# A change to a kernel

A Trainium2 kernel in raw Bass. Each change is traced through the code before it is run; then its result is given, and at the end why.

## The inputs

From the reference program:

~~~python
kernel_name = 'mk_recurrent_d2_jaxref_r8_5e4010'
~~~

The reference program's inputs, by name, type and shape:

~~~text
L0_attn_inputs: float32 [8, 1024, 128]
L0_attn_ln1_scale: float32 [128]
L0_attn_ln1_bias: float32 [128]
L0_attn_Wq: float32 [128, 16, 8]
L0_attn_bq: float32 [16, 8]
L0_attn_Wk: float32 [128, 16, 8]
L0_attn_bk: float32 [16, 8]
L0_attn_Wv: float32 [128, 16, 8]
L0_attn_bv: float32 [16, 8]
L0_attn_Wo: float32 [16, 8, 128]
L0_attn_bo: float32 [128]
L0_attn_ln2_scale: float32 [128]
L0_attn_ln2_bias: float32 [128]
L0_attn_W1: float32 [128, 512]
L0_attn_b1: float32 [512]
L0_attn_W2: float32 [512, 128]
L0_attn_b2: float32 [128]
L0_ffn_ln_gamma: float32 [128]
L0_ffn_ln_beta: float32 [128]
L0_ffn_abel_w: float32 [128, 128]
L0_ffn_abel_b: float32 [128]
L0_ffn_moe_gate_w: float32 [128, 8]
L0_ffn_moe_gate_b: float32 [8]
L0_ffn_ew1: float32 [8, 128, 256]
L0_ffn_eb1: float32 [8, 256]
L0_ffn_ew2: float32 [8, 256, 128]
L0_ffn_eb2: float32 [8, 128]
L0_ffn_gens: float32 [3, 128, 128]
L0_ffn_gc_w: float32 [256, 1]
L0_ffn_gc_b: float32 [1]
L1_attn_nu_log: float32 [32]
L1_attn_theta_log: float32 [32]
L1_attn_B_re: float32 [32, 128]
L1_attn_B_im: float32 [32, 128]
L1_attn_C_re: float32 [128, 32]
L1_attn_C_im: float32 [128, 32]
L1_attn_D_mat: float32 [128, 128]
L1_attn_W1: float32 [128, 512]
L1_attn_W2: float32 [512, 128]
L1_attn_res_logit: float32 []
L1_ffn_gate_w: float32 [128, 8]
L1_ffn_gate_b: float32 [8]
L1_ffn_rw1: float32 [8, 128, 256]
L1_ffn_rb1: float32 [8, 256]
L1_ffn_rw2: float32 [8, 128, 256]
L1_ffn_rb2: float32 [8, 256]
L1_ffn_rw3: float32 [8, 256, 128]
L1_ffn_rb3: float32 [8, 128]
L1_ffn_sw1: float32 [2, 128, 256]
L1_ffn_sb1: float32 [2, 256]
L1_ffn_sw2: float32 [2, 128, 256]
L1_ffn_sb2: float32 [2, 256]
L1_ffn_sw3: float32 [2, 256, 128]
L1_ffn_sb3: float32 [2, 128]
~~~

## The kernel

This version passes the check below. Parts that the changes do not touch are left out, as marked.

~~~python
from contextlib import ExitStack
import numpy as np
import concourse.bass as bass
from concourse import mybir
F32 = mybir.dt.float32
F32R = mybir.dt.float32r
I32 = mybir.dt.int32
ALU = mybir.AluOpType
ACT = mybir.ActivationFunctionType
AX = mybir.AxisListType
P = 128
B, S, D = 8, 1024, 128
T = S // P
C = 512
NC = S // C
TC = C // P
E = 8
NS = 2
HC = 2
MC = 4
KEPS = 0.001
N_STATE = 32
MAGIC = 12582912.0
HALF_PI_TURNS = 0.25
HIDDEN = []
for _c in range(NC):
    HIDDEN += [("E0", _c, e, k) for e in range(E) for k in range(HC)]
    HIDDEN += [("M0", _c, 0, k) for k in range(MC)]
for _c in range(NC):
    HIDDEN += [("E1", _c, e, k) for e in (*range(E, E + NS), *range(E)) for k in range(HC)]
    HIDDEN += [("M1", _c, 0, k) for k in range(MC)]
NH = len(HIDDEN)
RING = 6
SPLIT_RING = 4
LAG = 4
HOOKS = {
    0: ["TN.0"], 1: ["DEN.0"], 2: ["DEH.0"], 5: ["NUM.0"], 6: ["TN.1"], 7: ["O.0"], 8: ["LN2.0"], 9: ["DEN.1"],
    10: ["DEH.1"], 12: ["NUM.1"], 13: ["O.1"], 14: ["TY.0", "LN2.1"], 15: ["TX.0"], 16: ["AB.0"], 17: ["TX.1"],
    18: ["AB.1"], 19: ["EV.0"], 20: ["ROT.0"], 21: ["GT.0"], 22: ["MIX.0"], 23: ["SA.0"], 27: ["PA.0"], 29: ["TP.0"],
    30: ["LN3.0"], 31: ["TY.1"], 35: ["T3.0"], 36: ["GLB.0"], 37: ["RY.0"], 38: ["RZ.0"],
    39: ["EV.1"], 40: ["ROT.1"], 41: ["GT.1"], 42: ["WTB.0", "MIX.1"], 43: ["SA.1"], 46: ["PA.1"], 48: ["TP.1"],
    49: ["LN3.1", "BU.0"], 50: ["FO.0"], 52: ["Y.0", "NL.0"], 53: ["T3.1", "NL.1"], 54: ["GLB.1", "YS.0"], 55: ["RY.1"],
    56: ["RZ.1", "NZ.0"], 57: ["BU.1", "ZA.0"], 59: ["FO.1"], 61: ["Y.1"], 62: ["WTB.1"], 63: ["G1.0"], 64: ["S1.0"],
    65: ["YS.1"], 67: ["SB.0", "TF.0"], 68: ["PB.0", "FS.0"], 69: ["TF.1"], 70: ["TQ.0"], 71: ["GA.0"], 72: ["TA.0"],
    73: ["TA.1"], 74: ["KV.0"], 75: ["RX.0"], 76: ["KV.1"], 77: ["RX.1"], 78: ["KV.2"], 80: ["KV.3"], 82: ["WT.0"],
    84: ["Q.0"], 87: ["G1.1"], 88: ["WT.1", "S1.1", "FS.1"], 89: ["KVA.0"], 91: ["SB.1", "PB.1", "Q.1"], 92: ["TQ.1"],
}
NSLOT = max(max(HOOKS) + 1, NH + LAG)
STAGES = [_s for _j in sorted(HOOKS) for _s in HOOKS[_j]]
EARLY = [_s for _s in STAGES if _s.split(".")[0] in ("NL", "NZ", "ZA", "TA", "TF", "FS", "GA", "RX", "WT", "KV", "KVA", "Q")]
NEXT = [_s for _s in EARLY if _s.split(".")[0] not in ("NL", "NZ", "ZA", "FS", "RX")]
MISC = [_s for _s in STAGES if _s not in EARLY and _s.split(".")[0] not in
        ("LN2", "EV", "MIX", "SA", "PA", "LN3", "RY", "RZ", "DEH", "YS", "G1", "S1", "SB", "PB")]
LAST_STAGE = MISC[-1]
BANKED = [_s for _s in STAGES if _s in NEXT or _s in MISC]
def up_uses(j):
    return 2 if HIDDEN[j][0] == "E1" else 1
UP_OF = [sum(up_uses(k) for k in range(j)) for j in range(NH)]
NUP = UP_OF[-1] + up_uses(NH - 1)
PRODUCTS = [sum(HIDDEN[k][0][0] == "E" and HIDDEN[k][2] < E for k in range(j + 1)) for j in range(NH)]
NPROD = PRODUCTS[-1]
WB_OF, n_wb = {}, 0
for kind, c, e, k in HIDDEN:
    if kind[0] == "E" and e < E and k == 0:
        WB_OF[kind, c, e] = n_wb
        n_wb += 1
ACC = []
for kind, c, e, k in HIDDEN:
    if (kind, c) not in ACC:
        ACC.append((kind, c))
LAST = {kc: max(j for j in range(NH) if HIDDEN[j][:2] == kc) for kc in ACC}
FIRST = {kc: min(j for j in range(NH) if HIDDEN[j][:2] == kc) for kc in ACC}
VECS = {}
_n = 0
for _name, _w in (("ln1s", 1), ("ln1b", 1), ("gam", 1), ("bet", 1), ("ln2s", 1), ("ln2b", 1), ("bq", 1), ("b2", 1),
                  ("abb", 1), ("b1", MC), ("eb1", E * HC), ("rb1", E * HC), ("rb2", E * HC), ("sb1", NS * HC),
                  ("sb2", NS * HC), ("sb3", NS), ("nu", 1), ("theta", 1), ("gc", 2), ("gcb", 1), ("res", 1)):
    VECS[_name] = _n
    _n += _w
NVEC = _n
ROWS = {"bkv": 0, "gb0": 256, "gb1": 264, "bo": 272}
NROW = 400
W0 = {"ab": 0, "w1": 1, "w2": 1 + MC, "e1": 1 + 2 * MC}
NW0 = 1 + 2 * MC + E * HC
W1 = {"w1": NW0, "w2": NW0 + MC, "u1": NW0 + 2 * MC, "u2": NW0 + 2 * MC + (E + NS) * HC}
NW = NW0 + 2 * MC + 2 * (E + NS) * HC
N_SPLIT = {"E0": 0, "E1": 0}
def is_split(kind, e):
    return kind[0] == "M" or e < N_SPLIT[kind]
for _kind, _n in (("E0", E), ("E1", E + NS)):
    for _e in range(N_SPLIT[_kind]):
        W0[_kind, _e] = NW
        NW += HC
W1["bin"], W1["dm"] = NW, NW + 1
NW += 2
DOWN, NDOWN = {}, 0
for _kind, _n in (("E0", E), ("E1", E + NS)):
    for _e in range(N_SPLIT[_kind], _n):
        DOWN[_kind, _e] = NDOWN
        NDOWN += HC
SPLITS = [sum(is_split(HIDDEN[k][0], HIDDEN[k][2]) for k in range(j + 1)) for j in range(NH)]
NSPLIT = SPLITS[-1]
MATS = ["wkv", "wkv_", "wq", "wo", "cin"]
NMAT = len(MATS)
CONST = {"ident": (0, 128), "mask": (128, 128), "fold": (256, 128), "tie": (384, 64), "turn": (448, 1),
         "csign": (449, 1), "isign": (450, 1)}
NCONST = 451
def constants():
    c = np.zeros((P, NCONST), np.float32)
    p = np.arange(P)
    c[:, 0:128] = np.eye(P)
    c[:, 128:256] = (p[:, None] // 8) == (p[None, :] // 8)
    c[:, 256:384] = (p[:, None] % 64) == (p[None, :] % 64)
    e = np.arange(E)
    c[:, 384:448] = (e[None, :] < e[:, None]).astype(np.float32).reshape(1, 64)
    c[:, 448] = np.where(p < 64, HALF_PI_TURNS, 0.0)
    c[:, 449] = np.where(p < 32, 1.0, -1.0)
    c[:, 450] = np.where(p < 96, 1.0, -1.0)
    sel = np.concatenate([np.eye(E, dtype=np.float32)] * 2)
    steps = np.broadcast_to(np.arange(S, dtype=np.float32), (P, S))
    return c, sel, np.ascontiguousarray(steps)
EXPM_TERMS = 9
EXPM_SQUARINGS = 4
EXPM_STEPS = EXPM_TERMS + EXPM_SQUARINGS + 2
N_VECTOR_STEPS, N_VECTOR_EARLY = 24, 11
N_POOL_STEPS, N_POOL_EARLY = 20, 13
class Count:
    def __init__(self, sem, per, start=0):
        self.s, self.per, self.start = sem, per, start
    def at(self, i, k):
        i, ahead = i if isinstance(i, tuple) else (i, 0)
        return i * self.per + (self.start + ahead * self.per + k)
EXP_C = [1.9875691500E-4, 1.3981999507E-3, 8.3334519073E-3, 4.1665795894E-2, 1.6666665459E-1, 5.0000001201E-1]
def parts_of_inverse_two_pi(n):
    two_pi = 2 * 314159265358979323846264338327950288419716939937510582097494
    x = (10 ** 59 << 200) // two_pi
    out = []
    for _ in range(n):
        drop = x.bit_length() - 12
        part = (x >> drop) << drop
        out.append(float(part) * 2.0 ** -200)
        x -= part
    return out
def fused_kernel(nc, x, wpack, wdown, mats, vecs, rows, gates, ebias, gens, consts, sel, steps, out):
    with ExitStack() as ctx:
        def sb(name, shape, dt=F32):
            return ctx.enter_context(nc.sbuf_tensor(name, shape, dt))
        def sem(name, per=0, start=0):
            return Count(ctx.enter_context(nc.semaphore(name)), per, start)
        whi = sb("whi", [P, NW, P], F32R)
        wlo = sb("wlo", [P, NW, P], F32R)
        down = sb("down", [P, NDOWN, P])
        mat = sb("mat", [P, NMAT, P])
        vec = sb("vec", [P, NVEC])
        row = sb("row", [P, NROW])
        gate = sb("gate", [P, 2, E])
        eb = sb("eb", [2 * E, 2, P])
        ebh, ebl = sb("ebh", [2 * E, 2, P], F32R), sb("ebl", [2 * E, 2, P], F32R)
        con = sb("con", [P, NCONST])
        selr = sb("selr", [2 * E, E], F32R)
        rot = sb("rot", [P, P])
        table = sb("table", [P, S])
        x_tm = sb("x_tm", [P, T, D])
        zn = sb("zn", [P, T, D])
        za = sb("za", [P, T, D])
        zb = sb("zb", [P, T, D])
        aT = sb("aT", [P, NC, C])
        fhi = sb("fhi", [P, NC, C], F32R)
        flo = sb("flo", [P, NC, C], F32R)
        nT = sb("nT", [P, NC, C])
        kv = sb("kv", [P, T * 257])
        qT = sb("qT", [P, NC, C])
        sT = sb("sT", [P, NC, C])
        abT = sb("abT", [P, NC, C])
        kvb = sb("kvb", [P, 2, P])
        ghi = sb("ghi", [P, C], F32R)
        glo = sb("glo", [P, C], F32R)
        hid = sb("hid", [P, RING, C])
        hhi = sb("hhi", [P, SPLIT_RING, C], F32R)
        hlo = sb("hlo", [P, SPLIT_RING, C], F32R)
        wT = sb("wT", [2 * E, NC, C], F32R)
        stat = sb("stat", [P, T, 6])
        mv = sb("mv", [P, T, 2])
        va = sb("va", [P, 2, T])
        ra = sb("ra", [P, 2, T])
        rt = sb("rt", [P, 2, T])
        r1 = sb("r1", [P, 1, T])
        lg = sb("lg", [P, T, E])
        lw = sb("lw", [P, T, 2 * E])
        cmp1, cmp2 = (qT[:, 0, h * 256:(h + 1) * 256].rearrange("p (t e j) -> p t e j", e=E, j=E) for h in range(2))
        rank, wt = (qT[:, 1, h * 32:(h + 1) * 32].rearrange("p (t e) -> p t e", e=E) for h in range(2))
        top = qT[:, 1, 64:128].rearrange("p (t n) -> p t n", n=8)
        nmv = sb("nmv", [P, T, 2])
        nva, nra, nrt, nr1 = (sb(n, [P, w, T]) for n, w in (("nva", 2), ("nra", 2), ("nrt", 1), ("nr1", 1)))
        power = sb("power", [P, 1])
        pause = sb("pause", [P, 12])
        sm = sb("sm", [P, 4, T])
        one = sb("one", [P, 80])
        kvt = kv[:].rearrange("p (t n) -> p t n", n=257)
        tmp = [kv[:, q * C:(q + 1) * C] for q in range(4)]
        ident, mask, fold = con[:, 0:128], con[:, 128:256], con[:, 256:384]
        tie = con[:, 384:448].rearrange("p (a e j) -> p a e j", a=1, e=E)
        def flat(t):
            return t[:].rearrange("p a b -> p (a b)")
        def col(name, k=0):
            return vec[:, VECS[name] + k:VECS[name] + k + 1]
        ps = [ctx.enter_context(nc.psum_tensor(f"bank{n}", [P, C], F32)) for n in range(8)]
        acc_bank, wb_bank, up_bank, misc_bank = ps[0], (ps[1], ps[7]), ps[2:6], ps[6]
        ld_down = sem("ld_down")
        ld_con = sem("ld_con")
        ld_w = [sem(f"ld_w{r}") for r in range(2)]
        w_hi, stage_used = sem("w_hi"), sem("stage_used")
        setup_step, expm_ready, expm_product = sem("setup_step"), sem("expm_ready"), sem("expm_product")
        turns_ready, sines_ready = sem("turns_ready"), sem("sines_ready")
        turns_of_lambda, gamma_step, table_ready = sem("turns_of_lambda"), sem("gamma_step"), sem("table_ready")
        setup_done, power_set = sem("setup_done"), sem("power_set")
        x_loaded, stored = sem("x_loaded", 16), sem("stored", 16 * NC)
        z_loaded = sem("z_loaded", 16)
        up_full = sem("up_full", NUP)
        up_read = [sem(f"up_read{b}", NUP // 4) for b in range(4)]
        misc_full, misc_read = sem("misc_full", len(MISC)), sem("misc_read", len(MISC), 1)
        next_full, next_read = sem("next_full", len(NEXT)), sem("next_read", len(NEXT))
        acc_read = sem("acc_read", len(ACC))
        wb_full = sem("wb_full", n_wb)
        hid_prod, hid_hi, hid_lo = sem("hid_prod", NPROD), sem("hid_hi", NSPLIT), sem("hid_lo", NSPLIT)
        hid_used = sem("hid_used", NH)
        vector_step, vector_early = sem("vector_step", N_VECTOR_STEPS), sem("vector_early", N_VECTOR_EARLY)
        pool_step, pool_early = sem("pool_step", N_POOL_STEPS), sem("pool_early", N_POOL_EARLY)
        next_moments, zn_ready, zb_ready, za_ready = (sem(n, 1) for n in ("next_moments", "zn_ready", "zb_ready", "za_ready"))
        f_hi, f_lo = sem("f_hi", NC), sem("f_lo", NC)
        phi_k = sem("phi_k", T // 2)
        margin_ready, margin_tanh = sem("margin_ready", 1), sem("margin_tanh", 1)
        ranked0, ranked1 = sem("ranked0", NC), sem("ranked1", NC)
        weights0_ready, weights1_ready = sem("weights0_ready", NC), sem("weights1_ready", NC)
        moments2, moments3 = sem("moments2", NC), sem("moments3", NC)
        y2_ready, y2_hi, y2_lo = sem("y2_ready", NC), sem("y2_hi", NC), sem("y2_lo", NC)
        ffn_ready, ffn_tanh, g0_ready = sem("ffn_ready", NC), sem("ffn_tanh", NC), sem("g0_ready", NC)
        p0_ready, z3_ready, n3_hi = sem("p0_ready", NC), sem("z3_ready", NC), sem("n3_hi", NC)
        logits_ready, exp_ready = sem("logits_ready", NC), sem("exp_ready", NC)
        v_ready = sem("v_ready", NC)
        y_hi, y_lo, g1_ready, p1_ready = sem("y_hi", NC), sem("y_lo", NC), sem("g1_ready", NC), sem("p1_ready", NC)
        NSTAGE = (NW + 7) // 8
        stage = [flat(hid)[:, h * 1024:(h + 1) * 1024].rearrange("p (m n) -> p m n", n=P) for h in range(2)]
        sel_f = flat(hid)[0:2 * E, 2048:2048 + E]
        steps_, turns, turns_ = flat(x_tm), kv[:, 0:S], kv[:, S:2 * S]
        gen = flat(aT)[:, 0:6 * P].rearrange("p (k n) -> p k n", n=P)
# ... lines 247 to 249 left out
        def read_out(eng, i, name):
            order, read = (NEXT, next_read) if name in NEXT else (MISC, misc_read)
            eng.wait_ge(read.s, read.at(i, order.index(name) + 1))
        def slice_complete(eng, i, j):
            kind, c, e, k = HIDDEN[j]
            n = UP_OF[j] + up_uses(j) - 1
            if kind[0] == "E" and e < E:
                eng.wait_ge(hid_prod.s, hid_prod.at(i, PRODUCTS[j]))
            else:
                eng.wait_ge(up_read[n % 4].s, up_read[n % 4].at(i, n // 4 + 1))
        def acc_in(eng, i, kind, c):
            eng.wait_ge(hid_used.s, hid_used.at(i, LAST[kind, c] + 1))
        def acc_out(eng, i, kind, c):
            eng.wait_ge(acc_read.s, acc_read.at(i, ACC.index((kind, c)) + 1))
        def bank_of(eng, i, name):
            if name in NEXT:
                eng.wait_ge(next_full.s, next_full.at(i, NEXT.index(name) + 1))
                return misc_bank, next_read.s
            eng.wait_ge(misc_full.s, misc_full.at(i, MISC.index(name) + 1))
            return wb_bank[1] if name == LAST_STAGE else misc_bank, misc_read.s
        def mlp_input(kind, c):
            return (ghi[:], glo[:]) if kind[0] == "M" else (fhi[:, c, :], flo[:, c, :])
        block = ctx.enter_context(nc.Block())
        @block.sync
        def _(sp):
# ... lines 275 to 287 left out
            def store(i):
                for c in range(NC):
                    read_out(sp, i, f"TQ.{c}")
                    sp.dma_start(ov[i][:, c * TC:(c + 1) * TC, :], x_tm[:, c * TC:(c + 1) * TC, :]).then_inc(stored.s, 16)
            with sp.Fori(0, B - 1) as i:
                sp.wait_ge(misc_full.s, misc_full.at(i, MISC.index("TX.1") + 1))
                sp.wait_ge(y2_ready.s, y2_ready.at(i, NC))
                sp.dma_start(zn[:], xv[i + 1]).then_inc(z_loaded.s, 16)
# ... lines 296 to 301 left out
        def _(pool):
# ... lines 303 to 305 left out
            def wide(t, n):
                return t.unsqueeze(len(t.shape)).to_broadcast([*t.shape, n])
            def rsqrt(o, a):
                e = power[:]
                for _ in range(len(a.shape) - 2):
                    e = e.unsqueeze(1)
                return g.tensor_tensor(o, a, e.to_broadcast(list(a.shape)), ALU.pow)
            def steps_of(sem_, i):
                done = [0]
                def do(ins):
                    done[0] += 1
                    ins.then_inc(sem_.s, 1)
                    pool.wait_ge(sem_.s, sem_.at(i, done[0]))
                return do, done
            holds = [0]
            def hold():
                k = 1 + holds[0] % 11
                holds[0] += 1
                g.tensor_tensor(pause[:, k:k + 1], power[:], power[:], ALU.add)
            def scalars(*args):
                hold()
                return g.tensor_scalar(*args)
            def scaled(dst, src, tiles, scale, sem_):
                for t in tiles:
                    last = g.tensor_scalar(dst[:, t, :], src[:, t, :], scale[:, t:t + 1], None, ALU.mult)
                last.then_inc(sem_.s, 1)
            def normalise(dst, src, tiles, m, r):
                hold()
                for t in tiles:
                    last = g.tensor_scalar(dst[:, t, :], src[:, t, :], m[:, t, 0:1], r[:, 0, t:t + 1],
                                           ALU.subtract, ALU.mult)
                return last
            def split_weights(do, c, sem_):
                hi = lw[:, c * TC:(c + 1) * TC, 0:E]
                do(scalars(hi.bitcast(F32R), wt, 1.0, 0.0, ALU.mult, ALU.add))
                g.tensor_tensor(lw[:, c * TC:(c + 1) * TC, E:2 * E], wt, hi, ALU.subtract).then_inc(sem_.s, 1)
            def early(s, n, i, do):
                base = s.split(".")[0]
                if base == "NZ":
                    var = nmv[:, :, 1]
                    pool.wait_ge(next_moments.s, next_moments.at(n, 1))
# ... lines 347 to 354 left out
                    if i is not None:
                        pool.wait_ge(misc_full.s, misc_full.at(i, MISC.index("TY.1") + 1))
                    hold()
                    scaled(zb, zn, range(T), nra[:, 1, :], zb_ready)
                elif base == "ZA":
                    if i is not None:
                        pool.wait_ge(misc_full.s, misc_full.at(i, MISC.index("T3.1") + 1))
                        hold()
                    scaled(za, zn, range(T), nra[:, 0, :], za_ready)
                elif base == "KV":
                    h = int(s[-1])
                    read_out(pool, n, s)
                    scalars(kvt[:, 2 * h:2 * h + 2, 0:P], kvt[:, 2 * h:2 * h + 2, 0:P], 0.0, KEPS, ALU.max,
                                    ALU.add).then_inc(phi_k.s, 1)
                elif base == "RX":
                    c, q = int(s[-1]), cmp1[:, 0, 0:TC, :]
                    if c == 0:
# ... lines 372 to 379 left out
            def stage_pool(s, i, do):
                base, c = s.split(".")[0], int(s[-1])
                tiles = range(c * TC, (c + 1) * TC)
                if base in ("LN2", "LN3"):
                    ready, eps, dst, src, sem_ = ((moments2, 1e-6, zb, zn, y2_ready) if base == "LN2" else
                                                  (moments3, 1e-5, za, x_tm, z3_ready))
                    t0 = c * TC
# ... lines 387 to 389 left out
                    normalise(dst, src, tiles, mv, r1).then_inc(sem_.s, 1)
                elif base == "MIX":
                    read_out(pool, i, f"GT.{c}")
                    g.tensor_tensor(tmp[0], tmp[1], abT[:, c, :], ALU.subtract)
                    do(scalars(tmp[2], tmp[2], 0.5, 0.5, ALU.mult, ALU.add))
# ... lines 395 to 399 left out
                    g.tensor_tensor(abT[:, c, :], tmp[2], tmp[1], ALU.mult).then_inc(g0_ready.s, 1)
                elif base == "RZ":
                    pool.wait_ge(ranked1.s, ranked1.at(i, c + 1))
                    do(g.tensor_tensor(wt, rank, lg[:, c * TC:(c + 1) * TC, :], ALU.mult))
                    split_weights(do, c, weights1_ready)
            count = [0]
            def c_(n):
                return one[:, n:n + 1]
            def step(ins):
                count[0] += 1
                ins.then_inc(gamma_step.s, 1)
                pool.wait_ge(gamma_step.s, count[0])
                k, off = divmod(count[0] - GAMMA_FIRST, GAMMA_EVERY)
                if off == 0 and 0 <= k < len(between):
                    early(between[k], 0, None, do_first)
            def add(o, a, b):
                step(g.tensor_tensor(c_(o), c_(a), c_(b), ALU.add))
            def sub(o, a, b):
                step(g.tensor_tensor(c_(o), c_(a), c_(b), ALU.subtract))
            def mul(o, a, b):
                step(g.tensor_tensor(c_(o), c_(a), c_(b), ALU.mult))
            def lin(o, a, scale, shift=0.0):
                step(g.tensor_scalar(c_(o), c_(a), float(scale), float(shift), ALU.mult, ALU.add))
            U1, U2 = 10, 11
            def two_sum(s, e, a, b):
                add(s, a, b)
                sub(U1, s, a)
                sub(U2, s, U1)
                sub(U2, a, U2)
                sub(U1, b, U1)
                add(e, U2, U1)
            def cut(h, l, a):
                lin(U1, a, 4097.0)
                sub(l, U1, a)
                sub(h, U1, l)
                sub(l, a, h)
            def two_product(p, e, a, ah, al, b, bh, bl):
                mul(p, a, b)
                mul(U1, ah, bh)
                sub(e, U1, p)
                for x, y in ((ah, bl), (al, bh), (al, bl)):
                    mul(U1, x, y)
                    add(e, e, U1)
            def constant(o, value):
                step(g.memset(c_(o), float(value)))
            def near(value):
                hi = float(np.float32(value))
                return hi, float(value) - hi
            def top12(value):
                t = np.float32(np.float32(value) * np.float32(4097.0))
                hi = np.float32(t - np.float32(t - np.float32(value)))
                return float(hi), float(value) - float(hi)
            do_first, _ = steps_of(pool_early, 0)
            POOL_EARLY = [s for s in EARLY if s.split(".")[0] in ("NZ", "ZA", "KV", "RX")]
# ... lines 454 to 457 left out
            H, L = 7, 8
# ... lines 459 to 471 left out
            RH, RL, RA, RB = 18, 19, 20, 21
            two_sum(RH, RL, 16, 17)
            cut(RA, RB, RH)
            ZH, ZL, ZA, ZB = 22, 23, 24, 25
# ... lines 476 to 478 left out
            add(ZL, ZL, 12)
            cut(ZA, ZB, ZH)
            WH, WL, WA, WB = 26, 27, 28, 29
            two_product(WH, WL, ZH, ZA, ZB, ZH, ZA, ZB)
            mul(12, ZH, ZL)
            lin(12, 12, 2.0)
# ... lines 485 to 511 left out
            COS, SIN, M = 35, 36, 3
            add(COS, 17, 16)
            VH, VL, VA, VB = 37, 38, 39, 40
            two_product(VH, VL, RH, RA, RB, ZH, ZA, ZB)
            mul(12, RH, ZL)
            add(VL, VL, 12)
# ... lines 518 to 541 left out
            MX, MN, Y, Q = 41, 42, 43, 44
# ... lines 543 to 558 left out
            A, RS = 45, 46
# ... lines 560 to 581 left out
            def batch(i, more):
                do, done = steps_of(pool_step, i)
                do_early, done_early = steps_of(pool_early, (i, 1))
                for s in STAGES:
                    if s not in EARLY:
                        stage_pool(s, i, do)
                    elif more:
                        early(s, (i, 1), i, do_early)
                assert done[0] == N_POOL_STEPS and done_early[0] in (0, N_POOL_EARLY), ("pool", done, done_early)
# ... lines 591 to 595 left out
        def _(pe):
# ... lines 597 to 632 left out
            def filled(name, last):
                last.then_inc(next_full.s if name in NEXT else misc_full.s, 1)
            def transposes(name, i, src, c):
                bank = take(name, i)
                for t in range(TC):
                    last = tr(bank[:, t * P:(t + 1) * P], src[:, c * TC + t, :], ident)
                filled(name, last)
            def back(name, i, src, c):
                bank = take(name, i)
                for t in range(TC):
                    last = tr(bank[:, t * P:(t + 1) * P], src[:, c, t * P:(t + 1) * P], ident)
                filled(name, last)
            def turn_weights(name, i, c):
                bank = take(name, i)
                for t in range(TC):
                    last = tr(bank[0:2 * E, t * P:(t + 1) * P], lw[:, c * TC + t, :], ident)
                filled(name, last)
            def logits(name, i, src, tiles, layer):
                bank = take(name, i)
                for t in tiles:
                    o = t % len(tiles)
                    last = mm(bank[:, o * E:(o + 1) * E], src[:, t // TC, (t % TC) * P:(t % TC + 1) * P],
                              gate[:, layer, :], start=True, stop=True)
                filled(name, last)
            def gate_column(k):
                return col("gc", k).to_broadcast([P, P])
            def three(bank, w, parts, start, stop):
                hi, lo = parts
                mm(bank, whi[:, w, :], hi, start=start, stop=False)
                mm(bank, whi[:, w, :], lo, start=False, stop=False)
                return mm(bank, wlo[:, w, :], hi, start=False, stop=stop)
            def early(s, n, i):
                base, c = s.split(".")[0], int(s[-1])
                if base == "TA":
                    pe.wait_ge(za_ready.s, za_ready.at(n, 1))
                    transposes(s, n, za, c)
                elif base == "TF":
                    pe.wait_ge(zb_ready.s, zb_ready.at(n, 1))
                    transposes(s, n, zb, c)
                elif base == "KV":
                    bank = take(s, n)
                    for h in range(2):
# ... lines 675 to 677 left out
                    filled(s, last)
                elif base == "GA":
                    logits(s, n, sT, range(T), 0)
                elif base == "WT":
                    pe.wait_ge(weights0_ready.s, weights0_ready.at(n, c + 1))
                    turn_weights(s, n, c)
                elif base == "KVA":
                    pe.wait_ge(phi_k.s, phi_k.at(n, T // 2))
                    bank = take(s, n)
# ... lines 687 to 691 left out
            def stage_pe(s, i):
                base, c = s.split(".")[0], int(s[-1])
                if base == "TN":
                    pe.wait_ge(zn_ready.s, zn_ready.at(i, 1))
                    transposes(s, i, zn, c)
                elif base == "DEN":
                    read_out(pe, i, NEXT[-1])
                    filled(s, mm(take(s, i)[:], kvb[:, 1, :], qT[:, c, :], start=True, stop=True))
                elif base == "NUM":
                    filled(s, mm(take(s, i)[:], kvb[:, 0, :], qT[:, c, :], start=True, stop=True))
                elif base == "O":
# ... lines 703 to 706 left out
                    filled(s, last)
                elif base == "AB":
                    pe.wait_ge(f_lo.s, f_lo.at(i, c + 1))
                    filled(s, three(take(s, i)[:], W0["ab"], (fhi[:, c, :], flo[:, c, :]), True, True))
                elif base == "TY":
                    pe.wait_ge(y2_ready.s, y2_ready.at(i, c + 1))
                    transposes(s, i, zb, c)
                elif base == "TX":
                    transposes(s, i, zn, c)
                elif base == "ROT":
                    acc_out(pe, i, "E0", c)
                    filled(s, mm(take(s, i)[:], rot[:], tmp[0], start=True, stop=True))
                elif base == "GT":
                    bank = take(s, i)
                    mm(bank[:], gate_column(0), abT[:, c, :], start=True, stop=False)
                    filled(s, mm(bank[:], gate_column(1), tmp[1], start=False, stop=True))
                elif base == "TP":
                    pe.wait_ge(p0_ready.s, p0_ready.at(i, c + 1))
                    back(s, i, sT, c)
                elif base == "T3":
                    pe.wait_ge(z3_ready.s, z3_ready.at(i, c + 1))
                    transposes(s, i, za, c)
                elif base == "GLB":
                    logits(s, i, aT, range(c * TC, (c + 1) * TC), 1)
                elif base == "WTB":
                    pe.wait_ge(weights1_ready.s, weights1_ready.at(i, c + 1))
                    turn_weights(s, i, c)
                elif base == "BU":
                    filled(s, three(take(s, i)[:], W1["bin"], (fhi[:, c, :], flo[:, c, :]), True, True))
                elif base == "FO":
                    filled(s, mm(take(s, i)[:], fold, tmp[0], start=True, stop=True))
                elif base == "Y":
# ... lines 739 to 741 left out
                    filled(s, three(bank[:], W1["dm"], (fhi[:, c, :], flo[:, c, :]), False, True))
                elif base == "TQ":
                    pe.wait_ge(p1_ready.s, p1_ready.at(i, c + 1))
                    back(s, i, aT, c)
            def up_project(j, i):
                kind, c, e, k = HIDDEN[j]
                if j == FIRST[kind, c]:
# ... lines 749 to 752 left out
                    elif kind == "E1":
                        read_out(pe, i, f"T3.{c}")
                    elif kind == "M1":
                        pe.wait_ge(y_lo.s, y_lo.at(i, c + 1))
# ... lines 757 to 763 left out
            def broadcast(j, i):
                kind, c, e, k = HIDDEN[j]
                if kind[0] == "M" or e >= E or k:
                    return
                if e == 0:
                    read_out(pe, i, f"WT.{c}" if kind == "E0" else f"WTB.{c}")
                n = WB_OF[kind, c, e]
                if n >= 2:
                    pe.wait_ge(hid_prod.s, hid_prod.at(i, PRODUCTS[j] - 1 - HC))
                mm(wb_bank[n % 2][:], selr[:, e:e + 1].to_broadcast([2 * E, P]), wT[:, c, :], start=True, stop=True).then_inc(wb_full.s, 1)
# ... lines 774 to 814 left out
        def _(act):
# ... lines 816 to 823 left out
            def early(s, n, i):
                base, c = s.split(".")[0], int(s[-1])
                if base == "TA":
                    bank, read = bank_of(act, n, s)
                    a_(nT[:, c, :], bank[:], ACT.Identity, scale=col("ln1s"), bias=col("ln1b")).then_inc(read, 1)
                elif base == "TF":
                    if i is not None:
                        act.wait_ge(y_lo.s, y_lo.at(i, c + 1))
                    bank, read = bank_of(act, n, s)
                    a_(sT[:, c, :], bank[:], ACT.Identity, scale=col("gam"), bias=col("bet")).then_inc(read, 1)
                elif base == "FS":
                    read_out(act, n, f"TF.{c}")
                    if i is not None:
                        act.wait_ge(up_full.s, up_full.at(i, UP_OF[LAST["E1", c]] + 2))
                    a_(fhi[:, c, :], sT[:, c, :], ACT.Copy).then_inc(f_hi.s, 1)
                elif base == "GA":
                    act.wait_ge(margin_ready.s, margin_ready.at(n, 1))
                    a_(sm[:, 1, :], sm[:, 0, :], ACT.Tanh, scale=0.5).then_inc(margin_tanh.s, 1)
                elif base == "WT":
                    bank, read = bank_of(act, n, s)
                    a_(wT[:, c, :], bank[0:2 * E, :], ACT.Copy).then_inc(read, 1)
            def stage_act(s, i):
                base, c = s.split(".")[0], int(s[-1])
                if base == "TN":
                    bank, read = bank_of(act, i, s)
                    a_(aT[:, c, :], bank[:], ACT.Copy).then_inc(read, 1)
                elif base == "TX":
                    bank, read = bank_of(act, i, s)
                    act.wait_ge(f_lo.s, f_lo.at(i, c + 1))
                    a_(sT[:, c, :], bank[:], ACT.Copy).then_inc(read, 1)
                elif base == "AB":
                    bank, read = bank_of(act, i, s)
                    a_(abT[:, c, :], bank[:], ACT.Gelu, bias=col("abb")).then_inc(read, 1)
                elif base == "TY":
                    bank, read = bank_of(act, i, s)
                    if c:
# ... lines 860 to 862 left out
                    a_(ghi[:], tmp[3], ACT.Copy).then_inc(y2_hi.s, 1)
                elif base == "ROT":
                    bank, read = bank_of(act, i, s)
                    a_(tmp[1], bank[:], ACT.Copy).then_inc(read, 1)
                elif base == "GT":
                    bank, read = bank_of(act, i, s)
                    a_(tmp[2], bank[:], ACT.Tanh, scale=0.5, bias=one[:, 72:73]).then_inc(read, 1)
                elif base == "PA":
                    act.wait_ge(ffn_ready.s, ffn_ready.at(i, c + 1))
                    a_(tmp[2], tmp[1], ACT.Tanh, scale=0.5).then_inc(ffn_tanh.s, 1)
                elif base == "T3":
                    bank, read = bank_of(act, i, s)
                    a_(aT[:, c, :], bank[:], ACT.Copy)
                    a_(fhi[:, c, :], bank[:], ACT.Copy).then_inc(n3_hi.s, 1)
                elif base == "GLB":
                    act.wait_ge(logits_ready.s, logits_ready.at(i, c + 1))
                    a_(lg[:, c * TC:(c + 1) * TC, :], lg[:, c * TC:(c + 1) * TC, :], ACT.Exp).then_inc(exp_ready.s, 1)
                elif base == "WTB":
                    bank, read = bank_of(act, i, s)
                    a_(wT[:, c, :], bank[0:2 * E, :], ACT.Copy).then_inc(read, 1)
                elif base == "Y":
                    bank, read = bank_of(act, i, s)
                    a_(sT[:, c, :], bank[:], ACT.Copy).then_inc(read, 1)
                elif base == "G1":
                    acc_in(act, i, "E1", c)
                    a_(abT[:, c, :], acc_bank[:], ACT.Identity, bias=one[:, 74:75]).then_inc(acc_read.s, 1)
                elif base == "S1":
                    acc_out(act, i, "E1", c)
                    a_(abT[:, c, :], abT[:, c, :], ACT.Silu).then_inc(g1_ready.s, 1)
                elif base == "YS":
                    read_out(act, i, f"Y.{c}")
                    if c:
                        act.wait_ge(up_full.s, up_full.at(i, UP_OF[LAST["M1", c - 1]] + 1))
                    a_(ghi[:], sT[:, c, :], ACT.Copy).then_inc(y_hi.s, 1)
            def activate(j, i):
                kind, c, e, k = HIDDEN[j]
                n = UP_OF[j]
                act.wait_ge(up_full.s, up_full.at(i, n + up_uses(j)))
                if j >= RING:
                    act.wait_ge(hid_used.s, hid_used.at(i, j - RING + 1))
                f, b = {"E0": (ACT.Gelu, col("eb1", e * HC + k) if e < E else 0.0),
                        "M0": (ACT.Gelu_apprx_tanh, col("b1", k)),
                        "M1": (ACT.Gelu_apprx_tanh, 0.0),
                        "E1": (ACT.Silu, col("rb1", e * HC + k) if e < E else col("sb1", (e - E) * HC + k))}[kind]
                a_(hid[:, j % RING, :], up_bank[n % 4][:], f, bias=b).then_inc(up_read[n % 4].s, 1)
            def high(j, i):
                if not is_split(HIDDEN[j][0], HIDDEN[j][2]):
                    return
                m = SPLITS[j] - 1
                slice_complete(act, i, j)
                if m >= SPLIT_RING:
                    act.wait_ge(hid_used.s, hid_used.at(i, SPLITS.index(m - SPLIT_RING + 1) + 1))
                a_(hhi[:, m % SPLIT_RING, :], hid[:, j % RING, :], ACT.Copy).then_inc(hid_hi.s, 1)
            def batch(i, more):
                for j in range(NSLOT):
                    if j < NH:
                        activate(j, i)
                    for s in HOOKS.get(j, []):
                        if s.split(".")[0] == "G1":
                            stage_act(s, i)
                    if 1 <= j <= NH:
                        high(j - 1, i)
                    for s in HOOKS.get(j, []):
                        if s.split(".")[0] == "G1":
                            continue
                        if s not in EARLY:
# ... lines 929 to 938 left out
        def _(dve):
            v = nc.vector
            count = [0]
            def one_(n, w=1):
                return one[:, n:n + w]
            low_parts = [0]
            def low_part():
                g = low_parts[0]
                low_parts[0] += 1
                n = min(8, NW - 8 * g)
                dve.wait_ge(w_hi.s, g + 1)
                v.tensor_tensor(wlo[:, 8 * g:8 * g + n, :], stage[g % 2][:, 0:n, :],
                                whi[:, 8 * g:8 * g + n, :].bitcast(F32), ALU.subtract).then_inc(stage_used.s, 1)
            def pro(ins):
                count[0] += 1
                ins.then_inc(setup_step.s, 1)
                dve.wait_ge(setup_step.s, count[0])
                if count[0] % 8 == 0 and low_parts[0] < NSTAGE:
                    low_part()
            def rounded(dst, src):
                pro(v.tensor_scalar(dst, src, MAGIC, -MAGIC, ALU.add, ALU.add))
            nc_ = [0]
            def expm_step(ins):
                nc_[0] += 1
                ins.then_inc(expm_ready.s, 1)
                dve.wait_ge(expm_ready.s, nc_[0])
            def eye(k):
                return ident.rearrange("p (a n) -> p a n", a=1).to_broadcast([P, k, P])
# ... lines 967 to 1004 left out
            def steps_of(sem_, i):
                done = [0]
                def do(ins):
                    done[0] += 1
                    ins.then_inc(sem_.s, 1)
                    dve.wait_ge(sem_.s, sem_.at(i, done[0]))
                return do, done
            def wide(t, n):
                return t.unsqueeze(len(t.shape)).to_broadcast([*t.shape, n])
            def ranks(do, c):
                q = lg[:, c * TC:(c + 1) * TC, :]
                other = q.unsqueeze(2).to_broadcast([P, TC, E, E])
                own = q.unsqueeze(3).to_broadcast([P, TC, E, E])
                v.tensor_tensor(cmp1, other, own, ALU.is_gt)
                do(v.tensor_tensor(cmp2, other, own, ALU.is_ge))
                do(v.tensor_tensor(cmp2, cmp2, tie.to_broadcast([P, TC, E, E]), ALU.mult))
                do(v.tensor_tensor(cmp1, cmp1, cmp2, ALU.max))
                do(v.tensor_reduce(rank, cmp1, AX.X, ALU.add))
            def moments(do, src, tiles, st, m, sem_):
                for t in tiles:
                    last = v.bn_stats(st[:, t, :], src[:, t, :])
                do(last)
                v.memset(pause[:, 0:1], 0.0)
                for t in tiles:
                    last = v.bn_aggr(m[:, t, :], st[:, t, :])
                if sem_ is not None:
                    last.then_inc(sem_.s, 1)
            def early(s, n, i, do):
                base, c = s.split(".")[0], int(s[-1])
                if base == "NL":
                    dve.wait_ge(z_loaded.s, z_loaded.at(n, 16))
                    moments(do, zn, range(c * TC, (c + 1) * TC), stat, nmv, next_moments if c else None)
                elif base == "FS":
                    dve.wait_ge(f_hi.s, f_hi.at(n, c + 1))
                    v.tensor_tensor(flo[:, c, :], sT[:, c, :], fhi[:, c, :].bitcast(F32), ALU.subtract).then_inc(f_lo.s, 1)
                elif base == "KV":
                    bank, read = bank_of(dve, n, s)
                    bkv = row[:, 0:256].unsqueeze(1).to_broadcast([P, 2, 256])
                    if c == 0:
                        v.memset(kvt[:, :, 256:257], 1.0)
                    v.tensor_tensor(kvt[:, 2 * c:2 * c + 2, 0:256], bank[:].rearrange("p (t n) -> p t n", n=256), bkv,
                                    ALU.add).then_inc(read, 1)
                elif base == "GA":
                    bank, read = bank_of(dve, n, s)
                    gb = row[:, ROWS["gb0"]:ROWS["gb0"] + E].unsqueeze(1).to_broadcast([P, T, E])
# ... lines 1050 to 1055 left out
                    v.tensor_tensor(sm[:, 0, :], top[:, :, 0], top[:, :, 1], ALU.subtract).then_inc(margin_ready.s, 1)
                elif base == "RX":
                    if c:
                        dve.wait_ge(weights0_ready.s, weights0_ready.at(n, c))
                    ranks(do, c)
                    v.tensor_scalar(wt, rank, 0.0, None, ALU.is_equal)
                    v.tensor_scalar(cmp1[:, 0, 0:TC, :], rank, 1.0, None, ALU.is_equal).then_inc(ranked0.s, 1)
                elif base == "KVA":
                    bank, read = bank_of(dve, n, s)
                    v.tensor_tensor(kvb[:, 0, :], bank[:, 0:P], mask, ALU.mult)
# ... lines 1066 to 1091 left out
            NP_ = 6
# ... lines 1093 to 1105 left out
            A_, B_ = turns, turns_
# ... lines 1107 to 1132 left out
            def stage_dve(s, i, do):
                base, c = s.split(".")[0], int(s[-1])
                tiles = range(c * TC, (c + 1) * TC)
                if base == "DEN":
                    bank, read = bank_of(dve, i, s)
                    do(v.reciprocal(tmp[c][:, 0:C // 2], bank[:, 0:C // 2]))
                elif base == "DEH":
                    v.reciprocal(tmp[c][:, C // 2:C], misc_bank[:, C // 2:C]).then_inc(misc_read.s, 1)
                elif base == "NUM":
                    bank, read = bank_of(dve, i, s)
                    read_out(dve, i, f"DEN.{c}")
                    v.tensor_tensor(qT[:, c, :], bank[:], tmp[c], ALU.mult).then_inc(read, 1)
                elif base == "O":
# ... lines 1146 to 1149 left out
                    v.tensor_tensor(z, z, bank[:].rearrange("p (t n) -> p t n", n=P), ALU.add).then_inc(read, 1)
                elif base == "LN2":
                    read_out(dve, i, f"O.{c}")
                    moments(do, zn, tiles, stat, mv, moments2)
                elif base == "TY":
                    dve.wait_ge(y2_hi.s, y2_hi.at(i, c + 1))
                    v.tensor_tensor(glo[:], tmp[3], ghi[:].bitcast(F32), ALU.subtract).then_inc(y2_lo.s, 1)
                elif base == "EV":
                    acc_in(dve, i, "E0", c)
                    v.tensor_copy(tmp[0], acc_bank[:]).then_inc(acc_read.s, 1)
                elif base == "SA":
                    acc_in(dve, i, "M0", c)
                    v.scalar_tensor_tensor(out=sT[:, c, :], in0=acc_bank[:], scalar=col("b2"), in1=sT[:, c, :],
                                           op0=ALU.add, op1=ALU.add).then_inc(acc_read.s, 1)
                elif base == "PA":
                    acc_out(dve, i, "M0", c)
                    dve.wait_ge(g0_ready.s, g0_ready.at(i, c + 1))
                    v.scalar_tensor_tensor(out=sT[:, c, :], in0=sT[:, c, :], scalar=0.5, in1=abT[:, c, :],
                                           op0=ALU.mult, op1=ALU.mult).then_inc(p0_ready.s, 1)
                elif base in ("TP", "TQ"):
                    bank, read = bank_of(dve, i, s)
                    if s == "TP.0":
                        dve.wait_ge(x_loaded.s, x_loaded.at(i, 16))
                    z = x_tm[:, c * TC:(c + 1) * TC, :]
                    v.tensor_tensor(z, z, bank[:].rearrange("p (t n) -> p t n", n=P), ALU.add).then_inc(read, 1)
                elif base == "LN3":
                    read_out(dve, i, f"TP.{c}")
                    moments(do, x_tm, tiles, stat, mv, moments3)
                elif base == "T3":
                    bank, read = bank_of(dve, i, s)
                    dve.wait_ge(n3_hi.s, n3_hi.at(i, c + 1))
                    v.tensor_tensor(flo[:, c, :], bank[:], fhi[:, c, :].bitcast(F32), ALU.subtract).then_inc(read, 1)
                elif base == "GLB":
                    bank, read = bank_of(dve, i, s)
                    q = lg[:, c * TC:(c + 1) * TC, :]
# ... lines 1185 to 1190 left out
                    v.tensor_tensor(q, q, wide(m, E), ALU.subtract).then_inc(logits_ready.s, 1)
                elif base == "RY":
                    q, m = lg[:, c * TC:(c + 1) * TC, :], sm[:, 2, c * TC:(c + 1) * TC]
                    dve.wait_ge(exp_ready.s, exp_ready.at(i, c + 1))
                    do(v.tensor_reduce(m, q, AX.X, ALU.add))
                    do(v.reciprocal(m, m))
                    do(v.tensor_tensor(q, q, wide(m, E), ALU.mult))
                elif base == "RZ":
                    ranks(do, c)
                    v.tensor_scalar(rank, rank, 2.0, None, ALU.is_lt).then_inc(ranked1.s, 1)
                elif base == "BU":
                    bank, read = bank_of(dve, i, s)
                    if c == 0:
                        dve.wait_ge(table_ready.s, 1)
                    v.scalar_tensor_tensor(out=tmp[0], in0=bank[:], scalar=one_(13), in1=table[:, c * C:(c + 1) * C],
                                           op0=ALU.mult, op1=ALU.mult).then_inc(read, 1)
                elif base == "FO":
                    bank, read = bank_of(dve, i, s)
                    v.tensor_tensor_scan(tmp[1], one_(3).to_broadcast([P, C]), bank[:], 0.0 if c == 0 else one_(76),
# ... lines 1210 to 1212 left out
                    v.tensor_tensor(tmp[2], table[:, c * C:(c + 1) * C], tmp[1], ALU.mult).then_inc(v_ready.s, 1)
                elif base == "YS":
                    dve.wait_ge(y_hi.s, y_hi.at(i, c + 1))
                    v.tensor_tensor(glo[:], sT[:, c, :], ghi[:].bitcast(F32), ALU.subtract).then_inc(y_lo.s, 1)
                elif base == "SB":
                    acc_in(dve, i, "M1", c)
                    v.scalar_tensor_tensor(out=aT[:, c, :], in0=acc_bank[:], scalar=one_(71), in1=aT[:, c, :],
                                           op0=ALU.mult, op1=ALU.add).then_inc(acc_read.s, 1)
                elif base == "PB":
                    acc_out(dve, i, "M1", c)
                    dve.wait_ge(g1_ready.s, g1_ready.at(i, c + 1))
# ... lines 1224 to 1241 left out
            def low(j, i):
                if not is_split(HIDDEN[j][0], HIDDEN[j][2]):
                    return
                m = SPLITS[j] - 1
                dve.wait_ge(hid_hi.s, hid_hi.at(i, m + 1))
                v.tensor_tensor(hlo[:, m % SPLIT_RING, :], hid[:, j % RING, :], hhi[:, m % SPLIT_RING, :].bitcast(F32),
                                ALU.subtract).then_inc(hid_lo.s, 1)
            def batch(i, more):
                do, done = steps_of(vector_step, i)
                do_early, done_early = steps_of(vector_early, (i, 1))
                for j in range(NSLOT):
                    if j < NH:
                        multiply(j, i)
                    for s in HOOKS.get(j, []):
                        if s.split(".")[0] in ("EV", "SA", "SB"):
                            stage_dve(s, i, do)
                    if 1 <= j <= NH:
                        low(j - 1, i)
                    for s in HOOKS.get(j, []):
                        if s.split(".")[0] in ("EV", "SA", "SB"):
                            continue
                        if s not in EARLY:
# ... lines 1264 to 1270 left out
def kernel(**inputs):
# ... lines 1272 to 1275 left out
    def m(name):
        return a[name]
    def cat(parts, axis=0):
        return _np.ascontiguousarray(_np.concatenate(parts, axis=axis))
    def up(w):
        return _np.transpose(w, (1, 0, 2)).reshape(P, -1, P)
    def down(w):
        return _np.transpose(w.reshape(-1, P, D), (1, 0, 2))
    def cols(v):
        return v.reshape(-1, P).T
    def every(v):
        return _np.broadcast_to(v.reshape(1, -1), (P, v.size))
# ... lines 1288 to 1317 left out
    args = [nc.dram_tensor(k, v.shape, F32, kind="ExternalInput").ap() for k, v in arrays.items()]
    args.append(nc.dram_tensor("y_out", (B, S, D), F32, kind="ExternalOutput").ap())
# ... lines 1320 to 1323 left out
~~~

## The check

Each version is built for the chip and then run in the instruction-level simulator with its race detector on. The run must end, and the outputs must be finite and agree with the reference within bounds. A version can fail by a data race, a semaphore race, a deadlock, NaN or inf, wrong values, a read of memory that it has not written, or a refusal by the build. The simulator fills memory that was never written with NaN and refuses most reads of bytes that still belong to an earlier tile.

## Change 1, to the kernel above

~~~diff
--- before.py
+++ after.py
@@ -34,16 +34,17 @@
 SPLIT_RING = 4
 LAG = 4
 HOOKS = {
-    0: ["TN.0"], 1: ["DEN.0"], 2: ["DEH.0"], 5: ["NUM.0"], 6: ["TN.1"], 7: ["O.0"], 8: ["LN2.0"], 9: ["DEN.1"],
-    10: ["DEH.1"], 12: ["NUM.1"], 13: ["O.1"], 14: ["TY.0", "LN2.1"], 15: ["TX.0"], 16: ["AB.0"], 17: ["TX.1"],
-    18: ["AB.1"], 19: ["EV.0"], 20: ["ROT.0"], 21: ["GT.0"], 22: ["MIX.0"], 23: ["SA.0"], 27: ["PA.0"], 29: ["TP.0"],
-    30: ["LN3.0"], 31: ["TY.1"], 35: ["T3.0"], 36: ["GLB.0"], 37: ["RY.0"], 38: ["RZ.0"],
-    39: ["EV.1"], 40: ["ROT.1"], 41: ["GT.1"], 42: ["WTB.0", "MIX.1"], 43: ["SA.1"], 46: ["PA.1"], 48: ["TP.1"],
-    49: ["LN3.1", "BU.0"], 50: ["FO.0"], 52: ["Y.0", "NL.0"], 53: ["T3.1", "NL.1"], 54: ["GLB.1", "YS.0"], 55: ["RY.1"],
-    56: ["RZ.1", "NZ.0"], 57: ["BU.1", "ZA.0"], 59: ["FO.1"], 61: ["Y.1"], 62: ["WTB.1"], 63: ["G1.0"], 64: ["S1.0"],
-    65: ["YS.1"], 67: ["SB.0", "TF.0"], 68: ["PB.0", "FS.0"], 69: ["TF.1"], 70: ["TQ.0"], 71: ["GA.0"], 72: ["TA.0"],
-    73: ["TA.1"], 74: ["KV.0"], 75: ["RX.0"], 76: ["KV.1"], 77: ["RX.1"], 78: ["KV.2"], 80: ["KV.3"], 82: ["WT.0"],
-    84: ["Q.0"], 87: ["G1.1"], 88: ["WT.1", "S1.1", "FS.1"], 89: ["KVA.0"], 91: ["SB.1", "PB.1", "Q.1"], 92: ["TQ.1"],
+    0: ["TN.0"], 1: ["DEN.0"], 2: ["DEH.0"], 5: ["NUM.0"], 6: ["TN.1"], 7: ["O.0"], 8: ["LN2.0", "AB.0"], 9: ["DEN.1"],
+    10: ["DEH.1"], 12: ["NUM.1"], 13: ["O.1"], 14: ["TY.0", "LN2.1"], 15: ["TX.0"], 17: ["TX.1"],
+    19: ["EV.0"], 20: ["ROT.0"], 21: ["GT.0"], 22: ["MIX.0"], 23: ["SA.0"], 24: ["AB.1"], 27: ["PA.0"], 29: ["TP.0"],
+    30: ["LN3.0"], 31: ["TY.1"], 34: ["T3.0"], 35: ["GLB.0"], 36: ["RY.0"], 37: ["RZ.0"],
+    39: ["EV.1"], 40: ["ROT.1"], 41: ["GT.1"], 42: ["WTB.0", "MIX.1"], 43: ["SA.1"], 45: ["BU.0"], 46: ["PA.1"],
+    47: ["FO.0"], 48: ["TP.1"], 49: ["LN3.1"], 50: ["Y.0", "NL.0"], 51: ["NL.1", "NZ.0"], 52: ["YS.0"], 53: ["T3.1"],
+    55: ["BU.1"], 57: ["FO.1"], 58: ["Y.1"], 59: ["GLB.1"], 60: ["RY.1"], 61: ["RZ.1", "ZA.0"], 63: ["G1.0"],
+    64: ["S1.0"], 65: ["YS.1"], 66: ["WTB.1"], 67: ["SB.0", "TF.0"], 68: ["PB.0", "FS.0"], 69: ["TF.1"], 70: ["TQ.0"],
+    71: ["GA.0"], 72: ["TA.0"], 73: ["TA.1"], 74: ["KV.0"], 75: ["RX.0"], 76: ["KV.1"], 77: ["RX.1"], 78: ["KV.2"],
+    80: ["KV.3"], 82: ["WT.0"], 84: ["Q.0"], 87: ["G1.1"], 88: ["WT.1", "S1.1", "FS.1"], 89: ["KVA.0"],
+    91: ["SB.1", "PB.1", "Q.1"], 92: ["TQ.1"],
 }
 NSLOT = max(max(HOOKS) + 1, NH + LAG)
 STAGES = [_s for _j in sorted(HOOKS) for _s in HOOKS[_j]]
~~~

### Trace

1. The diff has one hunk, in `HOOKS`.
   - AB.0 moves 16→8 and AB.1 18→24: `abT`, the misc bank, reads of `fhi`/`flo`.
   - T3.0, GLB.0, RY.0 and RZ.0 each move one slot earlier: `aT`, `fhi`, `flo`, `lg`, `qT` scratch.
   - BU.0 49→45, FO.0 50→47, Y.0 52→50: `tmp[0..2]`, `sT`.
   - NL.0 52→50, NL.1 53→51, NZ.0 56→51, YS.0 54→52: `nmv`, `stat`, `zb`, `ghi`, `glo`.
   - BU.1 57→55, FO.1 59→57, Y.1 61→58: `tmp`, `sT`.
   - GLB.1 54→59, RY.1 55→60, RZ.1 56→61, ZA.0 57→61, WTB.1 62→66: `lg`, `sm`, `za`, `wT`.
   - `STAGES`, `MISC` and `BANKED` are rebuilt from the table.

2. Counts. No stage is added or removed, so `len(MISC)`, `len(NEXT)`, `N_VECTOR_STEPS` and `N_POOL_STEPS` keep their values. Waits use `MISC.index(...)`, which follows the new order. TQ.1 stays last, so `LAST_STAGE` still selects `wb_bank[1]`. DEN and DEH stay adjacent among banked stages, so the direct `misc_bank` read in DEH still meets the DEN contents. The body of `take` is left out; its queue of bank users changes only in order.

3. Is AB.0 at slot 8 fed? PE waits `f_lo.at(i, 1)`, and FS.0 for this batch was issued in the previous batch or the prologue. ACT writes `abT[:, 0, :]` from the bank. Its last reader in the old batch is PB.0, before TQ.0 in DVE order; `back(TQ.0)` waits `p1_ready`, and later bank users follow it. The next reader is GT.0 at 21. The new position is supplied.

4. AB.1 at 24. It comes after GT.0 and SA.0, and `abT[:, 1, :]` is first needed by GT.1 at 41. T3.1 overwrites `fhi[:, 1, :]` at 53, behind ACT's AB.1 bank read. MIX.0 touches only column 0 of `abT`.

5. Layout of slots: layer 0 covers j = 0..19 and 20..39. Layer 1 with c=0 covers 40..63, its experts 8 and 9 being j = 40..43 and expert 0 starting at 44. Layer 1 with c=1 covers 64..87, with expert 0 starting at 68. `broadcast` calls `read_out(pe, i, WTB.c)` at e == 0. WTB.0 at 42 is two slots before 44; WTB.1 at 66 is two slots before 68. The distance matches, so a broadcast lead that suits the first suits the second. T3.0 at 34 precedes its first consumer at 40.

6. BU.0 at slot 45. DVE executes:
   `v.scalar_tensor_tensor(out=tmp[0], in0=bank[:], scalar=one_(13), in1=table[...]...)`.
   Its printed waits are `bank_of(dve, i, s)`, which is `misc_full` for BU.0, and `table_ready`. Who else holds `tmp[0]` then? Pool in MIX.1 (slot 42) executes
   `g.tensor_tensor(tmp[0], tmp[1], abT[:, c, :], ALU.subtract)` after `read_out(pool, i, "GT.1")`.
   Is Pool's write complete before DVE's write?

7. In the old order DVE passed PA.1 (46) before BU.0 (49). PA has `dve.wait_ge(g0_ready.s, g0_ready.at(i, c + 1))`, and `g0_ready` is raised by the last instruction of MIX: `g.tensor_tensor(abT[:, c, :], tmp[2], tmp[1], ALU.mult).then_inc(g0_ready.s, 1)`. A `do(...)` wait earlier in MIX stands behind the `tmp[0]` write as well. That wait put all of MIX.1 ahead of BU.0. In the new order PA.1 at 46 is behind BU.0 at 45, so this edge no longer covers BU.0.

8. Is there another path from MIX.1 to DVE at 45?
   - `do` raises `pool_step`, and the printed waiter is Pool itself.
   - `ffn_ready.1` is consumed by ACT in PA.1, slot 46. ACT's program order puts `activate(45)` and WTB.0 (42) before it, so nothing ACT signals up to BU.0's slot carries it.
   - PE for BU.0 takes the bank after WTB.0, whose reader is ACT at slot 42. WTB.0 depends on `weights1_ready` from RZ.0, which Pool runs at slot 37, before MIX.1.
   - PE reaching slot 45 needs `up_read` and `hid` state from ACT at earlier slots, and `acc_read` from SA.1, which DVE gives after `acc_in` for M0 c=1. M0 uses `ghi`/`glo`, not the gate result.
   - `multiply`, `take` and parts of `up_project` are left out. Their known subjects are hidden slices, products and banks; no printed semaphore from MIX.1 other than `ffn_ready` and `g0_ready` exists for them, and `read_out` of GT.1 only shows that ACT wrote `tmp[2]`.
   So the two writes of `tmp[0]` on Pool and DVE are unordered. The lines of MIX between 395 and 399 are left out, so any further use of `tmp[0]` there is unseen; the printed write alone is enough for the conflict.

9. Can the conflict be met in time? GT.1's ACT read at 41 releases both MIX.1 and the bank for WTB.0 and then BU.0. Pool may still be in MIX.1 when DVE reaches slot 45, a few slots later. Queue position on two different engines gives no order, since the architecture page of the Trainium skill says engines run in parallel and are ordered only by semaphores.

10. FO.0 at 47 writes `tmp[1]` and `tmp[2]` on DVE. ACT's PA.1 reads `tmp[1]` and Pool multiplies `tmp[2]` by `tmp[1]`, but DVE has by then waited on `g0_ready` for c=1 at slot 46. This placement is closed by the PA wait, unlike BU.0.

11. YS.0 at 52 rewrites `ghi`. The M0 c=1 matmuls reading it end with j = 39, and ACT has waited `up_full` for them in `activate(39)`. Y.0 at 50 rewrites `sT[:, 0, :]`, whose reader TP.0 finished on PE well before.

12. BU.1 at 55 overwrites `tmp[0]` after PE's FO.0, and its `misc_full` wait implies FO.0's matmul. FO.1 at 57 overwrites `tmp[2]` after Y.0's matmul in the same way. MIX.1 is behind `g0_ready` by then.

13. NL at 50 and 51 shares `stat` with LN3.1 at 49, all on DVE with a `do` wait inside `moments`. NZ.0 at 51 writes `zb` behind `misc_full` of TY.1. ZA.0 at 61 waits for T3.1 (53). GLB.1 through RZ.1 keep their relative order, and RX.0 is at 75. No cyclic wait shows.

14. Weighing: every relocation examined keeps an ordering line except BU.0, which loses `g0_ready` ahead of its `tmp[0]` write. No deadlock is visible to stop the run first. The expected first failure is a race report on `tmp[0]`, Pool MIX.1 against DVE BU.0, in the first batch. The remaining doubt is an unseen wait in `take` or `multiply`.

Verdict before the run: it fails with a data race (chance of passing: 9 in 100).

### Result

The version failed with a data race.

~~~text
RaceCondition: Single-core race (core 0)
WRITE(kv) without proper synchronization with prior op READ(kv) which is Pool instruction #340, but this WRITE is only synchronized with Pool instructions through #334.
Prior Instruction I-797 :  PL TensorTensor wait:S[pool_step]>=R[Pool_tmp_794] out=[dt.float32@kv_set+512:[[2056, 128], [1, 512]]] in=[dt.float32@kv_set:[[2056, 128], [1, 512]], dt.float32@aT_set+512:[[1024, 128], [1, 512]]] op=AluOpType.add  update:S[ffn_ready]++1
Current Instruction I-5511 : DVE TensorScalarPtr wait:S[table_ready]>=1 out=[dt.float32@kv_set:[[2056, 128], [1, 512]]] in=[dt.float32@bank6_set:[[512, 128], [1, 512]], dt.float32@one_set+13:[[80, 128], [1, 1]], dt.float32@table_set:[[1024, 128], [1, 512]]] op0=AluOpType.mult reverse0=False op1=AluOpType.mult reverse1=False apply_transpose=False is_tensor_scalar_addr=False is_scalar_tensor_tensor=True is_tensor_tensor_scan=False negate_second_output=False  update:S[misc_read]++1
~~~

## Trying a fix

Steps 6 to 8 found this fault. The message's WRITE(kv) is DVE BU.0 filling `tmp[0]` (I-5511); the prior READ(kv) is Pool #340 (I-797), MIX.1's add that raises `ffn_ready`; DVE has seen Pool only through #334. BU.0 needs MIX.1's `ffn_ready` first.

~~~diff
--- before.py
+++ after.py
@@ -1203,4 +1203,5 @@
                     bank, read = bank_of(dve, i, s)
                     if c == 0:
+                        dve.wait_ge(ffn_ready.s, ffn_ready.at(i, NC))
                         dve.wait_ge(table_ready.s, 1)
                     v.scalar_tensor_tensor(out=tmp[0], in0=bank[:], scalar=one_(13), in1=table[:, c * C:(c + 1) * C],
~~~

The second `ffn_ready` count of the batch comes from the very read in the message, so BU.0's write follows it. Waiting for `g0_ready` would also draw in ACT's tanh at slot 46; `ffn_ready` likely needs only GT.1 and earlier work, so a cycle is unlikely. FO.0 keeps PA.1's wait. Doubt remains over a later use of `tmp[0]` in the left-out MIX lines and a second race among the other moved stages. Chance of passing: 82 in 100.

The patched version passed the check.

The run confirms that the `ffn_ready` wait in `BU.0` cures the fault with the slots of the change kept; the patched version was not run on a chip. It gives up the overlap of `BU.0` on DVE with MIX.1 on Pool up to that add. That MIX.1 uses `tmp[0]` no later, and needs only GT.1 and earlier work before the add, was guessed at left-out lines. The run showed no race or deadlock there.

## Why change 1 failed

The deciding rule is in the code and the message: a buffer may be rewritten only once a wait covers its last reader on another engine. Before the change `PA.1` supplied that cover with its `g0_ready` wait, which is met only by MIX's last product, issued on Pool after the add.

The architecture page of the Trainium skill says engines run in parallel and order only through semaphores, so a chip could overwrite `tmp[0]` before Pool reads it. That is not run.

The trace in hindsight. The forecast of the trace was right, decided by steps 6 to 8. The trace argued from the printed `tmp[0]` write in MIX.1; the message names a later `tmp[0]` read by a left-out add in the same stage, with the same missing edge.

Step 2 is false in "DEN and DEH stay adjacent among banked stages": `MISC` excludes DEH, so DEH is not banked. DEN's bank is held because only DEH raises `misc_read` for it.

Step 5 is false in "T3.0 at 34 precedes its first consumer at 40": `GLB.0`, now at slot 35, already reads the columns of `aT` that `T3.0` fills. It still comes after `T3.0` in the new table, so the race does not turn on this.

Step 8 rested partly on unseen `take` and `multiply`; the message settles that they carry no edge past #334. The patched version keeps `FO.0` at slot 47, and its pass agrees with step 10.

To carry over. When a slot table moves a stage earlier on one engine, list the waits in the stages it now overtakes, and check for each shared scratch buffer that some remaining wait still covers the other engine's last read and write.
